# A change to a kernel

A Trainium2 kernel in raw Bass. Each change is traced through the code before it is run; then its result is given, and at the end why.

## The inputs

The reference program's inputs, by name, type and shape:

~~~text
x: float32 [4, 64, 256, 256]
L0_conv_z: float32 [1, 256, 33]
L0_conv_Xw1: float32 [33, 64]
L0_conv_Xb1: float32 [64]
L0_conv_Xw2: float32 [64, 64]
L0_conv_Xb2: float32 [64]
L0_conv_Xw3: float32 [64, 64]
L0_conv_Xb3: float32 [64]
L0_conv_Xwo: float32 [64, 64]
L0_conv_Xfreq: float32 [1, 64]
L0_conv_Yw1: float32 [33, 64]
L0_conv_Yb1: float32 [64]
L0_conv_Yw2: float32 [64, 64]
L0_conv_Yb2: float32 [64]
L0_conv_Yw3: float32 [64, 64]
L0_conv_Yb3: float32 [64]
L0_conv_Ywo: float32 [64, 64]
L0_conv_Yfreq: float32 [1, 64]
L0_conv_bias: float32 [64]
~~~

## The kernel

This version passes the check below.

~~~python
import math
from contextlib import ExitStack
import concourse.bass as bass
from concourse import mybir
F32 = mybir.dt.float32
F32R = mybir.dt.float32r
I32 = mybir.dt.int32
ALU = mybir.AluOpType
ACT = mybir.ActivationFunctionType
AX_X = mybir.AxisListType.X
P = 128
B, C, S = 4, 64, 256
EMB, ORDER = 33, 64
HB = S // P
IMG = HB * S
STRIDE = 9
GROUPS = -(-S // STRIDE)
N_SAMPLES = -(-(B * S * S) // STRIDE)
EPS = 0.01
N_ITER = 5
PAIRS = B // 2
GLEN = S + P
MAGIC = 1.5 * 2.0 ** 23
TWO_PI = 2 * math.pi
PI_HI = 6.28125
PI_MID = math.floor((TWO_PI - PI_HI) * 2.0 ** 21) / 2.0 ** 21
PI_LO = TWO_PI - PI_HI - PI_MID
PI_BELOW = 3.1415925
MIN_DEC = -math.log(0.01) / 1.5
MAX_DEC = -math.log(0.01) / 0.3
UNROLL = 4
X_SLOTS = 4
TROWS = 8
TILES = PAIRS * (P // TROWS)
T_SLOTS = 4
O_SLOTS = 2
UNITS = TROWS // 2
def conv_whiten(nc, x, zt, w1, b1, w2, b2, w3, b3, wo, freq, bias, out):
    g_dram = nc.dram_tensor("filters", [2 * C, GLEN], F32, kind="Internal").ap()
    y_dram = nc.dram_tensor("convolved", [C, P, B * IMG], F32, kind="Internal").ap()
    with ExitStack() as ctx:
        def sb(name, shape, dt=F32):
            return ctx.enter_context(nc.sbuf_tensor(name, shape, dt))
        def sem(name):
            return ctx.enter_context(nc.semaphore(name))
        XW, YW, PW = B * IMG, B * IMG, B * HB * GROUPS * STRIDE
        z_cols = (C + 1) * B * HB * GROUPS
        arena_cols = X_SLOTS * XW + 2 * YW + 2 * PW + z_cols
        arena = sb("arena", [P, arena_cols])
        at = 0
        x_sb = [arena[:, at + k * XW:at + (k + 1) * XW] for k in range(X_SLOTS)]
        at += X_SLOTS * XW
        y_sb = [arena[:, at + k * YW:at + (k + 1) * YW] for k in range(2)]
        at += 2 * YW
        masked = [arena[:, at + k * PW:at + (k + 1) * PW].rearrange("p (i w) -> p i w", i=B * HB)
                  for k in range(2)]
        at += 2 * PW
        z_sb = arena[:, at:at + z_cols].rearrange("p (c s) -> p c s", c=C + 1)
        mask_scratch = [arena[:, at + k * YW:at + (k + 1) * YW] for k in range(3)]
        TW = TROWS * IMG
        t_in = [arena[:, k * TW:(k + 1) * TW] for k in range(T_SLOTS)]
        assert T_SLOTS * TW <= at and O_SLOTS * TW <= z_cols
        t_out = [arena[:, at + k * TW:at + (k + 1) * TW] for k in range(O_SLOTS)]
        mask = sb("mask", [P, B * HB * S])
        hankel = [sb(f"hankel{k}", [P, 2, S]) for k in range(2)]
        tx = [sb(f"tx{k}", [P, S]) for k in range(2)]
        ty_hi = [sb(f"ty_hi{k}", [P, S], F32R) for k in range(2)]
        ty_lo = [sb(f"ty_lo{k}", [P, S], F32R) for k in range(2)]
        v_hi = [sb(f"v_hi{k}", [P, 2 * IMG], F32R) for k in range(2)]
        v_lo = [sb(f"v_lo{k}", [P, 2 * IMG], F32R) for k in range(2)]
        bias_sb = sb("bias_sb", [P, C])
        zt_sb = sb("zt_sb", [EMB, S])
        w1_sb = sb("w1_sb", [EMB, 2 * ORDER])
        w2_sb, w3_sb, wo_sb = (sb(n, [P, P]) for n in ("w2_sb", "w3_sb", "wo_sb"))
        col = sb("col", [P, 4])
        arg, turns, hid = sb("arg", [P, S]), sb("turns", [P, S]), sb("hid", [P, S])
        pos_i, pos, decay = sb("pos_i", [P, S], I32), sb("pos", [P, S]), sb("decay", [P, S])
        chan_i, chan = sb("chan_i", [P, 1], I32), sb("chan", [P, 1])
        rate = sb("rate", [P, 1])
        filt = sb("filt", [P, GLEN])
        ident, ident15, ident_eps = (sb(n, [P, P]) for n in ("ident", "ident15", "ident_eps"))
        halves = sb("halves", [P, P])
        cov, sq = sb("cov", [P, P]), sb("sq", [P, P])
        ym = [sb(f"ym{k}", [P, P]) for k in range(2)]
        zm = [sb(f"zm{k}", [P, P]) for k in range(2)]
        tm = sb("tm", [P, P])
        dmat = sb("dmat", [P, P])
        small = sb("small", [P, 8])
        ps = ctx.enter_context(nc.psum_tensor("ps", [P, 8, S * 2], F32))
        ps_v = [ps[:, 2 * k:2 * k + 2, :] for k in range(2)]
        ps_y = [ps[:, 4 + 2 * k:6 + 2 * k, :] for k in range(2)]
        params_loaded, w_zeroed = sem("params_loaded"), sem("w_zeroed")
        pool_step, ident_ready, mask_ready = sem("pool_step"), sem("ident_ready"), sem("mask_ready")
        pos_ready, f_mm, f_dve, f_sin = sem("pos_ready"), sem("f_mm"), sem("f_dve"), sem("f_sin")
        decay_ready, filt_ready, filt_stored = sem("decay_ready"), sem("filt_ready"), sem("filt_stored")
        x_loaded = [sem(f"x_loaded{k}") for k in range(X_SLOTS)]
        hankel_loaded = [sem(f"hankel_loaded{k}") for k in range(2)]
        flipped, ty_lo_done = sem("flipped"), sem("ty_lo_done")
        v_mm, v_hi_done, v_lo_done = sem("v_mm"), sem("v_hi_done"), sem("v_lo_done")
        y_mm, y_done, masked_done, z_done = sem("y_mm"), sem("y_done"), sem("masked_done"), sem("z_done")
        y_stored = [sem(f"y_stored{k}") for k in range(2)]
        cov_mm, n_mm, n_dve, n_act = sem("cov_mm"), sem("n_mm"), sem("n_dve"), sem("n_act")
        d_ready = sem("d_ready")
        t_loaded = [sem(f"t_loaded{k}") for k in range(T_SLOTS)]
        t_mm = [sem(f"t_mm{u}") for u in range(UNITS)]
        t_act, t_dve = sem("t_act"), sem("t_dve")
        t_stored = [sem(f"t_stored{k}") for k in range(O_SLOTS)]
        def channels(eng, step):
            n = C // UNROLL
            for cc in range(UNROLL):
                step(0, cc)
            with eng.Fori(1, n - 1) as i:
                for cc in range(UNROLL):
                    step(i, cc)
            for cc in range(UNROLL):
                step(n - 1, cc)
        def wait(eng, s, value):
            if not isinstance(value, int) or value > 0:
                eng.wait_ge(s, value)
        def channel(i, cc):
            return i * UNROLL + cc
        def known(i, c):
            return not isinstance(i, int) or 0 <= c < C
        def stored_before(t, k):
            return (t - k % O_SLOTS) * (32 // O_SLOTS)
        def tile_loop(eng, step):
            for k in range(T_SLOTS):
                step(k, k)
            with eng.Fori(1, TILES // T_SLOTS - 1) as j:
                for k in range(T_SLOTS):
                    step(j * T_SLOTS + k, k)
            for k in range(T_SLOTS):
                step(TILES - T_SLOTS + k, k)
        block = ctx.enter_context(nc.Block())
        @block.sync
        def _(sp):
            sp.dma_start(zt_sb[:], zt).then_inc(params_loaded, 16)
            sp.dma_start(w1_sb[:], w1).then_inc(params_loaded, 16)
            for j, v in enumerate((b1, b2, b3, freq)):
                sp.dma_start(col[:, j:j + 1], v).then_inc(params_loaded, 16)
            sp.dma_start(bias_sb[:], bias.to_broadcast([P, C])).then_inc(params_loaded, 16)
            sp.wait_ge(w_zeroed, 3)
            for w_sb, w in ((w2_sb, w2), (w3_sb, w3), (wo_sb, wo)):
                for k in range(2):
                    h = slice(k * ORDER, (k + 1) * ORDER)
                    sp.dma_start(w_sb[h, h], w[h, :]).then_inc(params_loaded, 16)
            def load_x(i, cc, ahead):
                c = channel(i, cc + ahead)
                if not known(i, c):
                    return
                wait(sp, y_done, PAIRS * (c - X_SLOTS) + PAIRS)
                sp.dma_start(x_sb[(cc + ahead) % X_SLOTS], x[bass.ds(c, 1), :, :].rearrange("o p n -> (o p) n")).then_inc(
                    x_loaded[(cc + ahead) % X_SLOTS], 16)
            def load_hankel(i, cc, ahead):
                c = channel(i, cc + ahead)
                if not known(i, c):
                    return
                k = (cc + ahead) % 2
                wait(sp, flipped, c - 1)
                wait(sp, ty_lo_done, c - 1)
                src = bass.AP(tensor=g_dram.tensor, offset=c * GLEN, ap=[[1, P], [C * GLEN, 2], [1, S]])
                sp.dma_start(hankel[k][:], src).then_inc(hankel_loaded[k], 16)
            def store_y(i, cc, behind):
                c = channel(i, cc - behind)
                if not known(i, c):
                    return
                k = (cc - behind) % 2
                wait(sp, y_done, PAIRS * (c + 1))
                sp.dma_start(y_dram[bass.ds(c, 1), :, :].rearrange("o p n -> (o p) n"), y_sb[k]).then_inc(y_stored[k], 16)
            for c in range(X_SLOTS - 1):
                load_x(0, 0, c)
            sp.wait_ge(filt_ready, 1)
            sp.dma_start(g_dram, filt[:]).then_inc(filt_stored, 16)
            sp.wait_ge(filt_stored, 16)
            load_hankel(0, 0, 0)
            load_hankel(0, 0, 1)
            def step(i, cc):
                load_hankel(i, cc, 2)
                load_x(i, cc, X_SLOTS - 1)
                store_y(i, cc, 1)
            channels(sp, step)
            store_y(C // UNROLL - 1, UNROLL, 1)
            for k in range(2):
                sp.wait_ge(y_stored[k], 16 * (C // 2))
            sp.wait_ge(z_done, C)
            sp.wait_ge(y_done, PAIRS * C)
            def load_tile(t, k):
                for b in range(2):
                    src = bass.AP(tensor=y_dram.tensor,
                                  offset=(t - k % PAIRS) * (TROWS * B * IMG // PAIRS) + (k % PAIRS * 2 + b) * IMG,
                                  ap=[[P * B * IMG, C], [B * IMG, TROWS], [1, IMG]])
                    sp.dma_start(t_in[k][b * C:(b + 1) * C, :].rearrange("c (r n) -> c r n", r=TROWS),
                                 src).then_inc(t_loaded[k], 16)
            def store_tile(t, k):
                for b in range(2):
                    dst = bass.AP(tensor=out.tensor,
                                  offset=(t - k % PAIRS) * (TROWS * S // PAIRS) + (k % PAIRS * 2 + b) * C * S * S,
                                  ap=[[S * S, C], [P * S, HB], [1, TROWS * S]])
                    sp.dma_start(dst, t_out[k % O_SLOTS][b * C:(b + 1) * C, :].rearrange(
                        "c (h n) -> c h n", h=HB)).then_inc(t_stored[k % O_SLOTS], 16)
            ahead = T_SLOTS - 1
            def tile(t, k):
                if not isinstance(t, int) or t + ahead < TILES:
                    wait(sp, t_mm[UNITS - 1], t)
                    load_tile(t + ahead, (k + ahead) % T_SLOTS)
                sp.wait_ge(t_act, 2 * t + 2)
                sp.wait_ge(t_dve, 2 * t + 2)
                store_tile(t, k)
            for k in range(ahead):
                load_tile(k, k)
            tile_loop(sp, tile)
            for k in range(O_SLOTS):
                sp.wait_ge(t_stored[k], 32 * (TILES // O_SLOTS))
        @block.gpsimd
        def _(pool):
            n_step = [0]
            def chained(ins):
                n_step[0] += 1
                ins.then_inc(pool_step, 1)
                pool.wait_ge(pool_step, n_step[0])
            for w_sb in (w2_sb, w3_sb, wo_sb):
                nc.gpsimd.memset(w_sb[:], 0.0).then_inc(w_zeroed, 1)
            nc.gpsimd.memset(filt[:], 0.0)
            nc.gpsimd.iota(pos_i[:], pattern=[[-1, S]], base=S - 1, channel_multiplier=0)
            chained(nc.gpsimd.iota(chan_i[:], pattern=[[0, 1]], base=0, channel_multiplier=1))
            nc.gpsimd.tensor_copy(pos[:], pos_i[:])
            nc.gpsimd.tensor_copy(chan[:], chan_i[:]).then_inc(pos_ready, 1)
            idx_i, idx, near = mask_scratch[0].bitcast(I32), mask_scratch[1], mask_scratch[2]
            chained(nc.gpsimd.iota(idx_i.rearrange("p (b h w) -> p b h w", b=B, h=HB),
                                   pattern=[[(S * S) % STRIDE, B], [(S * P) % STRIDE, HB], [1, S]],
                                   base=0, channel_multiplier=S % STRIDE))
            chained(nc.gpsimd.tensor_copy(idx, idx_i))
            chained(nc.gpsimd.tensor_scalar(near, idx, 1.0 / STRIDE, MAGIC, ALU.mult, ALU.add))
            chained(nc.gpsimd.tensor_scalar(near, near, MAGIC, float(STRIDE), ALU.subtract, ALU.mult))
            chained(nc.gpsimd.tensor_tensor(idx, idx, near, ALU.subtract))
            nc.gpsimd.tensor_scalar(mask[:], idx, 0.0, None, ALU.is_equal).then_inc(mask_ready, 1)
            for k in range(2):
                nc.gpsimd.memset(masked[k][:, :, S:], 0.0)
            chained(nc.gpsimd.memset(ident[:], 0.0))
            chained(nc.gpsimd.affine_select(out=ident[:], in_=ident[:], compare_op=ALU.not_equal, fill=1.0,
                                            base=0, pattern=[[-1, P]], channel_multiplier=1))
            nc.gpsimd.tensor_scalar(ident15[:], ident[:], 1.5, None, ALU.mult)
            nc.gpsimd.tensor_scalar(ident_eps[:], ident[:], EPS, None, ALU.mult)
            nc.gpsimd.memset(cov[:], 0.0)
            nc.gpsimd.memset(halves[:], 0.5).then_inc(ident_ready, 1)
            pool.wait_ge(mask_ready, 1)
            nc.gpsimd.memset(z_sb[:, C, :], 1.0).then_inc(ident_ready, 1)
            pool.wait_ge(ident_ready, 2)
            def split_ty(i, cc, ahead):
                c = channel(i, cc + ahead)
                if not known(i, c):
                    return
                k = (cc + ahead) % 2
                wait(pool, flipped, c + 1)
                nc.gpsimd.tensor_tensor(ty_lo[k][:], hankel[k][:, 1, ::-1], ty_hi[k][:].bitcast(F32),
                                        ALU.subtract).then_inc(ty_lo_done, 1)
            def mask_y(i, cc, behind):
                c = channel(i, cc - behind)
                if not known(i, c):
                    return
                k = (cc - behind) % 2
                wait(pool, y_done, PAIRS * (c + 1))
                wait(pool, z_done, c - 1)
                nc.gpsimd.tensor_tensor(masked[k][:, :, 0:S], y_sb[k].rearrange("p (i w) -> p i w", w=S),
                                        mask[:].rearrange("p (i w) -> p i w", w=S),
                                        ALU.mult).then_inc(masked_done, 1)
            split_ty(0, 0, 0)
            def step(i, cc):
                split_ty(i, cc, 1)
                mask_y(i, cc, 1)
            channels(pool, step)
            mask_y(C // UNROLL - 1, UNROLL, 1)
        @block.scalar
        def _(act):
            for layer in range(3):
                act.wait_ge(f_dve, layer + 1)
                nc.scalar.activation(hid[:], arg[:], ACT.Sin).then_inc(f_sin, 1)
            act.wait_ge(f_dve, 4)
            nc.scalar.activation(decay[:], pos[:], ACT.Exp, scale=rate[:]).then_inc(decay_ready, 1)
            def flip(i, cc, ahead):
                c = channel(i, cc + ahead)
                if not known(i, c):
                    return
                k = (cc + ahead) % 2
                act.wait_ge(hankel_loaded[k], 16 * (c // 2 + 1) if isinstance(c, int)
                            else 16 * (i * (UNROLL // 2) + (cc + ahead) // 2 + 1))
                wait(act, v_mm, PAIRS * (c - 1))
                nc.scalar.copy(tx[k][:], hankel[k][:, 0, ::-1])
                wait(act, y_mm, PAIRS * (c - 1))
                wait(act, ty_lo_done, c - 1)
                nc.scalar.copy(ty_hi[k][:], hankel[k][:, 1, ::-1]).then_inc(flipped, 1)
            def round_v(i, cc, pair):
                q = channel(i, cc) * PAIRS + pair
                wait(act, v_mm, q + 1)
                wait(act, y_mm, q - 1)
                nc.scalar.copy(v_hi[pair][:], ps_v[pair].rearrange("p a n -> p (a n)")).then_inc(v_hi_done, 1)
            flip(0, 0, 0)
            def step(i, cc):
                round_v(i, cc, 0)
                flip(i, cc, 1)
                round_v(i, cc, 1)
            channels(act, step)
            act.wait_ge(n_mm, 1)
            nc.scalar.activation(small[:, 1:2], ps[:, 1, 0:1], ACT.Sqrt).then_inc(n_act, 1)
            act.wait_ge(n_act, 1)
            nc.scalar.activation(small[:, 3:4], small[:, 1:2], ACT.Sqrt).then_inc(n_act, 1)
            act.wait_ge(d_ready, 1)
            def tile(t, k):
                for u in (0, 2):
                    act.wait_ge(t_mm[u], t + 1)
                    if u == 0:
                        wait(act, t_stored[k % O_SLOTS], stored_before(t, k))
                    src = ps[:, 2 * u:2 * u + 2, :].rearrange("p r (h w) -> p r h w", h=HB)
                    dst = t_out[k % O_SLOTS].rearrange("p (h r w) -> p r h w", h=HB, r=TROWS)[:, 2 * u:2 * u + 2]
                    nc.scalar.activation(dst, src, ACT.Identity, bias=small[:, 6:7]).then_inc(t_act, 1)
            tile_loop(act, tile)
        @block.vector
        def _(dve):
            step_sem = ctx.enter_context(nc.semaphore("dve_step"))
            n_step = [0]
            def chained(ins):
                n_step[0] += 1
                ins.then_inc(step_sem, 1)
                dve.wait_ge(step_sem, n_step[0])
            dve.wait_ge(params_loaded, 16 * 13)
            for layer in range(3):
                dve.wait_ge(f_mm, layer + 1)
                chained(nc.vector.tensor_scalar(arg[:], ps[:, 0, 0:S], col[:, layer:layer + 1], col[:, 3:4],
                                                ALU.add, ALU.mult))
                chained(nc.vector.tensor_scalar(turns[:], arg[:], 1.0 / TWO_PI, MAGIC, ALU.mult, ALU.add))
                chained(nc.vector.tensor_scalar(turns[:], turns[:], MAGIC, None, ALU.subtract))
                for part in (PI_HI, PI_MID, PI_LO):
                    chained(nc.vector.scalar_tensor_tensor(arg[:], turns[:], -part, arg[:], ALU.mult, ALU.add))
                nc.vector.tensor_scalar(arg[:], arg[:], PI_BELOW, -PI_BELOW, ALU.min, ALU.max).then_inc(f_dve, 1)
                dve.wait_ge(f_sin, layer + 1)
            dve.wait_ge(pos_ready, 1)
            step = (MAX_DEC - MIN_DEC) / (C - 1)
            chained(nc.vector.tensor_scalar(rate[0:C, :], chan[0:C, :], -step, -MIN_DEC, ALU.mult, ALU.add))
            chained(nc.vector.tensor_scalar(rate[C:P, :], chan[C:P, :], -step, C * step - MIN_DEC, ALU.mult, ALU.add))
            nc.vector.tensor_scalar(rate[:], rate[:], 1.0 / (S - 1), None, ALU.mult).then_inc(f_dve, 1)
            dve.wait_ge(decay_ready, 1)
            chained(nc.vector.tensor_scalar(decay[0:C, :], decay[0:C, :], 1.0 / (2 * S), None, ALU.mult))
            dve.wait_ge(f_mm, 4)
            nc.vector.tensor_tensor(filt[:, 0:S], ps[:, 0, 0:S], decay[:], ALU.mult).then_inc(filt_ready, 1)
            def split_v(i, cc, pair):
                q = channel(i, cc) * PAIRS + pair
                wait(dve, v_hi_done, q + 1)
                nc.vector.tensor_tensor(v_lo[pair][:], ps_v[pair].rearrange("p a n -> p (a n)"),
                                        v_hi[pair][:].bitcast(F32), ALU.subtract).then_inc(v_lo_done, 1)
            def finish_y(i, cc, pair):
                c = channel(i, cc)
                if not known(i, c):
                    return
                q = c * PAIRS + pair
                if pair == 0:
                    stored = 16 * (c // 2) if isinstance(c, int) else 16 * (i * (UNROLL // 2) + cc // 2)
                    wait(dve, y_stored[cc % 2], stored)
                    wait(dve, masked_done, c - 1)
                wait(dve, y_mm, q + 1)
                half = slice(pair * 2 * IMG, (pair + 1) * 2 * IMG)
                nc.vector.scalar_tensor_tensor(y_sb[cc % 2][:, half], x_sb[cc % X_SLOTS][:, half],
                                               bias_sb[:, bass.ds(c, 1)],
                                               ps_y[pair].rearrange("p a n -> p (a n)"),
                                               ALU.mult, ALU.add).then_inc(y_done, 1)
            def sum_masked(i, cc, behind):
                c = channel(i, cc - behind)
                if not known(i, c):
                    return
                wait(dve, masked_done, c + 1)
                nc.vector.tensor_reduce(z_sb[:, bass.ds(c, 1), :].rearrange("p o s -> p (o s)"),
                                        masked[(cc - behind) % 2].rearrange("p i (j u) -> p (i j) u", u=STRIDE),
                                        AX_X, ALU.add).then_inc(z_done, 1)
            def step(i, cc):
                split_v(i, cc, 0)
                finish_y(i, cc - 1, 1)
                sum_masked(i, cc, 2)
                split_v(i, cc, 1)
                finish_y(i, cc, 0)
            channels(dve, step)
            last = C // UNROLL - 1
            finish_y(last, UNROLL - 1, 1)
            sum_masked(last, UNROLL, 2)
            sum_masked(last, UNROLL + 1, 2)
            dve.wait_ge(cov_mm, 1)
            for k in range(2):
                h = slice(k * C, (k + 1) * C)
                chained(nc.vector.scalar_tensor_tensor(cov[h, h], ps[h, 0, 0:C], 1.0 / N_SAMPLES,
                                                       ident_eps[h, h], ALU.mult, ALU.add))
            nc.vector.tensor_scalar(small[:, 5:6], ps[:, 0, C:C + 1], 1.0 / N_SAMPLES, None, ALU.mult)
            chained(nc.vector.tensor_tensor(sq[:], cov[:], cov[:], ALU.mult))
            nc.vector.tensor_reduce(small[:, 0:1], sq[:], AX_X, ALU.add).then_inc(n_dve, 1)
            dve.wait_ge(n_act, 1)
            chained(nc.vector.reciprocal(small[:, 2:3], small[:, 1:2]))
            nc.vector.tensor_scalar(ym[0][:], cov[:], small[:, 2:3], None, ALU.mult).then_inc(n_dve, 1)
            dve.wait_ge(n_act, 2)
            chained(nc.vector.reciprocal(small[:, 4:5], small[:, 3:4]))
            n = 1
            for it in range(N_ITER):
                if it == 0:
                    nc.vector.scalar_tensor_tensor(tm[:], ym[0][:], -0.5, ident15[:], ALU.mult, ALU.add
                                                   ).then_inc(n_dve, 1)
                else:
                    n += 1
                    dve.wait_ge(n_mm, n)
                    nc.vector.scalar_tensor_tensor(tm[:], ps[:, 1, 0:P], -0.5, ident15[:], ALU.mult, ALU.add
                                                   ).then_inc(n_dve, 1)
                a = (it + 1) % 2
                if it < N_ITER - 1:
                    n += 1
                    dve.wait_ge(n_mm, n)
                    nc.vector.tensor_copy(ym[a][:], ps[:, 2, 0:P])
                    nc.vector.tensor_copy(zm[a][:], ps[:, 3, 0:P]).then_inc(n_dve, 1)
                else:
                    n += 1
                    dve.wait_ge(n_mm, n)
                    nc.vector.tensor_scalar(dmat[:], ps[:, 3, 0:P], small[:, 4:5], None, ALU.mult).then_inc(n_dve, 1)
            dve.wait_ge(n_mm, n + 1)
            nc.vector.tensor_scalar(small[:, 6:7], ps[:, 1, 0:1], -1.0, None, ALU.mult).then_inc(d_ready, 1)
            dve.wait_ge(d_ready, 1)
            def tile(t, k):
                for u in (1, 3):
                    dve.wait_ge(t_mm[u], t + 1)
                    if u == 1:
                        wait(dve, t_stored[k % O_SLOTS], stored_before(t, k))
                    src = ps[:, 2 * u:2 * u + 2, :].rearrange("p r (h w) -> p r h w", h=HB)
                    dst = t_out[k % O_SLOTS].rearrange("p (h r w) -> p r h w", h=HB, r=TROWS)[:, 2 * u:2 * u + 2]
                    nc.vector.tensor_scalar(dst, src, small[:, 6:7], None, ALU.add).then_inc(t_dve, 1)
            tile_loop(dve, tile)
        @block.tensor
        def _(pe):
            mm = nc.tensor.matmul
            pe.wait_ge(params_loaded, 16 * 13)
            mm(ps[:, 0, 0:S], w1_sb[:], zt_sb[:], start=True, stop=True).then_inc(f_mm, 1)
            for layer, w_sb in enumerate((w2_sb, w3_sb, wo_sb)):
                pe.wait_ge(f_sin, layer + 1)
                mm(ps[:, 0, 0:S], w_sb[:], hid[:], start=True, stop=True).then_inc(f_mm, 1)
            pe.wait_ge(filt_ready, 1)
            def make_v(i, cc, pair):
                c = channel(i, cc)
                if not known(i, c):
                    return
                q = c * PAIRS + pair
                if pair == 0:
                    k = cc % X_SLOTS
                    pe.wait_ge(x_loaded[k], 16 * (c // X_SLOTS + 1) if isinstance(c, int)
                               else 16 * (i + cc // X_SLOTS + 1))
                    wait(pe, flipped, c + 1)
                wait(pe, v_lo_done, q - 1)
                xs = x_sb[cc % X_SLOTS].rearrange("p (b h w) -> p b h w", b=B, h=HB)
                for im in range(2):
                    for m in range(HB):
                        cols = slice(m * P, (m + 1) * P)
                        for kb in range(HB):
                            last = mm(ps_v[pair][:, im, m * S + kb * P:(m + 1) * S],
                                      xs[:, pair * 2 + im, kb, cols], tx[cc % 2][:, 0:S - kb * P],
                                      start=(kb == 0), stop=(kb == HB - 1))
                last.then_inc(v_mm, 1)
            def make_y(i, cc, pair):
                q = channel(i, cc) * PAIRS + pair
                wait(pe, v_lo_done, q + 1)
                if pair == 0:
                    wait(pe, ty_lo_done, channel(i, cc) + 1)
                wait(pe, y_done, q - 1)
                hi = v_hi[pair][:].rearrange("p (a m h) -> p a m h", a=2, m=HB)
                lo = v_lo[pair][:].rearrange("p (a m h) -> p a m h", a=2, m=HB)
                t_hi, t_lo = ty_hi[cc % 2], ty_lo[cc % 2]
                for im in range(2):
                    for m in range(HB):
                        rows = slice(m * P, (m + 1) * P)
                        for kb in range(HB):
                            o = ps_y[pair][:, im, m * S + kb * P:(m + 1) * S]
                            w = slice(0, S - kb * P)
                            mm(o, hi[:, im, kb, rows], t_hi[:, w], start=(kb == 0), stop=False)
                            mm(o, hi[:, im, kb, rows], t_lo[:, w], start=False, stop=False)
                            last = mm(o, lo[:, im, kb, rows], t_hi[:, w], start=False, stop=(kb == HB - 1))
                last.then_inc(y_mm, 1)
            make_v(0, 0, 0)
            def step(i, cc):
                make_v(i, cc, 1)
                make_y(i, cc, 0)
                make_v(i, cc + 1, 0)
                make_y(i, cc, 1)
            channels(pe, step)
            pe.wait_ge(z_done, C)
            pe.wait_ge(ident_ready, 2)
            pe.wait_ge(v_lo_done, PAIRS * C)
            slots = B * HB * GROUPS
            for s in range(slots):
                for k in range(2):
                    last = mm(ps[k * C:(k + 1) * C, 0, 0:C + 1], z_sb[:, 0:C, s], z_sb[:, :, s],
                              start=(s == 0), stop=(s == slots - 1))
            last.then_inc(cov_mm, 1)
            pe.wait_ge(n_dve, 1)
            mm(ps[:, 1, 0:1], halves[:], small[:, 0:1], start=True, stop=True).then_inc(n_mm, 1)
            n = 2
            for it in range(N_ITER):
                a = it % 2
                zz = ident if it == 0 else zm[a]
                if it > 0:
                    n += 1
                    pe.wait_ge(n_dve, n)
                    mm(ps[:, 1, 0:P], zz[:], ym[a][:], start=True, stop=True).then_inc(n_mm, 1)
                n += 1
                pe.wait_ge(n_dve, n)
                if it < N_ITER - 1:
                    mm(ps[:, 2, 0:P], ym[a][:], tm[:], start=True, stop=True)
                mm(ps[:, 3, 0:P], tm[:], zz[:], start=True, stop=True).then_inc(n_mm, 1)
            pe.wait_ge(n_dve, n + 1)
            mm(ps[:, 1, 0:1], dmat[:], small[:, 5:6], start=True, stop=True).then_inc(n_mm, 1)
            pe.wait_ge(d_ready, 1)
            def tile(t, k):
                pe.wait_ge(t_loaded[k], (t - k) * (32 // T_SLOTS) + 32)
                for u in range(4):
                    wait(pe, t_dve if u % 2 else t_act, 2 * (t - 1) + 1 + u // 2 if not (isinstance(t, int) and t == 0) else 0)
                    for r in range(2):
                        row = 2 * u + r
                        last = mm(ps[:, row, :], dmat[:], t_in[k][:, row * IMG:(row + 1) * IMG],
                                  start=True, stop=True)
                    last.then_inc(t_mm[u], 1)
            tile_loop(pe, tile)
def kernel(**inputs):
    import numpy as np
    import concourse.bacc as bacc
    from concourse.bass_utils import run_bass_kernel_spmd
    a = {k: np.asarray(v) for k, v in inputs.items()}
    x = a["x"].reshape(B, C, HB, P, S).transpose(1, 3, 0, 2, 4).reshape(C, P, B * IMG)
    def both(name, axis):
        pair = [a[f"L0_conv_{n}{name}"] for n in "XY"]
        return np.concatenate([v.reshape(-1, 1) if v.size == ORDER else v for v in pair], axis=axis)
    arrays = {
        "x": x,
        "zt": a["L0_conv_z"][0, ::-1, :].T,
        "w1": both("w1", 1), "b1": both("b1", 0), "w2": both("w2", 0), "b2": both("b2", 0),
        "w3": both("w3", 0), "b3": both("b3", 0), "wo": both("wo", 0), "freq": both("freq", 0),
        "bias": a["L0_conv_bias"].reshape(1, C),
    }
    arrays = {k: np.ascontiguousarray(v) for k, v in arrays.items()}
    nc = bacc.Bacc("TRN2", target_bir_lowering=False, num_devices=1)
    aps = [nc.dram_tensor(k, v.shape, mybir.dt.from_np(v.dtype), kind="ExternalInput").ap()
           for k, v in arrays.items()]
    out = nc.dram_tensor("out", [B, C, S, S], F32, kind="ExternalOutput").ap()
    conv_whiten(nc, *aps, out)
    r = run_bass_kernel_spmd(nc, [arrays], core_ids=[0])
    return r.results[0]["out"]
~~~

## The check

Each version is built for the chip and then run in the instruction-level simulator with its race detector on. The run must end, and the outputs must be finite and agree with the reference within bounds. A version can fail by a data race, a semaphore race, a deadlock, NaN or inf, wrong values, a read of memory that it has not written, or a refusal by the build. The simulator fills memory that was never written with NaN and refuses most reads of bytes that still belong to an earlier tile. The race detector takes semaphore waits and drains, with what follows from them, as order. Queue order serves between TensorE's matmuls and transposes, except in the row-tile case below; on another engine it does not order a compute instruction's write after an earlier compute instruction's read, whatever the distance. It also counts as data races, when nothing orders them, two engines on one PSUM bank and 32-partition quadrant, reads included; two matmuls from different row tiles of one tiling mode into one bank and quadrant; and two Pool instructions in which different Q7 cores both read or both write the same 16 partitions, the cores being counted from each operand's start partition. A wait on an engine's compute instruction covers its earlier compute instructions. Most reads of SBUF or PSUM bytes last written under another tensor's name are refused, padding included.

## Change 1, to the kernel above

~~~diff
--- before.py
+++ after.py
@@ -63,11 +63,14 @@
         t_out = [arena[:, at + k * TW:at + (k + 1) * TW] for k in range(O_SLOTS)]
         mask = sb("mask", [P, B * HB * S])
         hankel = [sb(f"hankel{k}", [P, 2, S]) for k in range(2)]
-        tx = [sb(f"tx{k}", [P, S]) for k in range(2)]
-        ty_hi = [sb(f"ty_hi{k}", [P, S], F32R) for k in range(2)]
-        ty_lo = [sb(f"ty_lo{k}", [P, S], F32R) for k in range(2)]
-        v_hi = [sb(f"v_hi{k}", [P, 2 * IMG], F32R) for k in range(2)]
-        v_lo = [sb(f"v_lo{k}", [P, 2 * IMG], F32R) for k in range(2)]
+        t_hi = [sb(f"t_hi{k}", [P, 2, S], F32R) for k in range(2)]
+        t_lo = [sb(f"t_lo{k}", [P, 2, S], F32R) for k in range(2)]
+        t_f32 = [sb(f"t_f32{k}", [P, 2, P]) for k in range(2)]
+        x_hi = [sb(f"x_hi{k}", [P, B, S], F32R) for k in range(2)]
+        x_lo = [sb(f"x_lo{k}", [P, B, S], F32R) for k in range(2)]
+        v_hi = [sb(f"v_hi{k}", [P, 2, S], F32R) for k in range(2)]
+        v_lo = [sb(f"v_lo{k}", [P, 2, S], F32R) for k in range(2)]
+        v_f32 = [sb(f"v_f32{k}", [P, 2, S]) for k in range(2)]
         bias_sb = sb("bias_sb", [P, C])
         zt_sb = sb("zt_sb", [EMB, S])
         w1_sb = sb("w1_sb", [EMB, 2 * ORDER])
@@ -79,7 +82,7 @@
         rate = sb("rate", [P, 1])
         filt = sb("filt", [P, GLEN])
         ident, ident15, ident_eps = (sb(n, [P, P]) for n in ("ident", "ident15", "ident_eps"))
-        halves = sb("halves", [P, P])
+        halves, twice, sums = sb("halves", [P, P]), sb("twice", [P, P]), sb("sums", [P, C + 1])
         cov, sq = sb("cov", [P, P]), sb("sq", [P, P])
         ym = [sb(f"ym{k}", [P, P]) for k in range(2)]
         zm = [sb(f"zm{k}", [P, P]) for k in range(2)]
@@ -95,12 +98,13 @@
         decay_ready, filt_ready, filt_stored = sem("decay_ready"), sem("filt_ready"), sem("filt_stored")
         x_loaded = [sem(f"x_loaded{k}") for k in range(X_SLOTS)]
         hankel_loaded = [sem(f"hankel_loaded{k}") for k in range(2)]
-        flipped, ty_lo_done = sem("flipped"), sem("ty_lo_done")
+        flipped, t_lo_done = sem("flipped"), sem("t_lo_done")
+        x_hi_done, x_lo_done = sem("x_hi_done"), sem("x_lo_done")
         v_mm, v_hi_done, v_lo_done = sem("v_mm"), sem("v_hi_done"), sem("v_lo_done")
         y_mm, y_done, masked_done, z_done = sem("y_mm"), sem("y_done"), sem("masked_done"), sem("z_done")
         y_stored = [sem(f"y_stored{k}") for k in range(2)]
         cov_mm, n_mm, n_dve, n_act = sem("cov_mm"), sem("n_mm"), sem("n_dve"), sem("n_act")
-        d_ready = sem("d_ready")
+        sums_ready, d_ready = sem("sums_ready"), sem("d_ready")
         t_loaded = [sem(f"t_loaded{k}") for k in range(T_SLOTS)]
         t_mm = [sem(f"t_mm{u}") for u in range(UNITS)]
         t_act, t_dve = sem("t_act"), sem("t_dve")
@@ -131,6 +135,8 @@
                     step(j * T_SLOTS + k, k)
             for k in range(T_SLOTS):
                 step(TILES - T_SLOTS + k, k)
+        def row_block_0(slot):
+            return x_sb[slot].rearrange("p (b h w) -> p b h w", b=B, h=HB)[:, :, 0, :]
         block = ctx.enter_context(nc.Block())
         @block.sync
         def _(sp):
@@ -157,7 +163,7 @@
                     return
                 k = (cc + ahead) % 2
                 wait(sp, flipped, c - 1)
-                wait(sp, ty_lo_done, c - 1)
+                wait(sp, t_lo_done, c - 1)
                 src = bass.AP(tensor=g_dram.tensor, offset=c * GLEN, ap=[[1, P], [C * GLEN, 2], [1, S]])
                 sp.dma_start(hankel[k][:], src).then_inc(hankel_loaded[k], 16)
             def store_y(i, cc, behind):
@@ -241,19 +247,21 @@
                                             base=0, pattern=[[-1, P]], channel_multiplier=1))
             nc.gpsimd.tensor_scalar(ident15[:], ident[:], 1.5, None, ALU.mult)
             nc.gpsimd.tensor_scalar(ident_eps[:], ident[:], EPS, None, ALU.mult)
+            for k in range(2):
+                nc.gpsimd.tensor_copy(twice[0:C, k * C:(k + 1) * C], ident[0:C, 0:C])
             nc.gpsimd.memset(cov[:], 0.0)
             nc.gpsimd.memset(halves[:], 0.5).then_inc(ident_ready, 1)
             pool.wait_ge(mask_ready, 1)
             nc.gpsimd.memset(z_sb[:, C, :], 1.0).then_inc(ident_ready, 1)
             pool.wait_ge(ident_ready, 2)
-            def split_ty(i, cc, ahead):
+            def split_x(i, cc, ahead):
                 c = channel(i, cc + ahead)
                 if not known(i, c):
                     return
                 k = (cc + ahead) % 2
-                wait(pool, flipped, c + 1)
-                nc.gpsimd.tensor_tensor(ty_lo[k][:], hankel[k][:, 1, ::-1], ty_hi[k][:].bitcast(F32),
-                                        ALU.subtract).then_inc(ty_lo_done, 1)
+                wait(pool, x_hi_done, c + 1)
+                nc.gpsimd.tensor_tensor(x_lo[k][:], row_block_0((cc + ahead) % X_SLOTS),
+                                        x_hi[k][:].bitcast(F32), ALU.subtract).then_inc(x_lo_done, 1)
             def mask_y(i, cc, behind):
                 c = channel(i, cc - behind)
                 if not known(i, c):
@@ -264,9 +272,9 @@
                 nc.gpsimd.tensor_tensor(masked[k][:, :, 0:S], y_sb[k].rearrange("p (i w) -> p i w", w=S),
                                         mask[:].rearrange("p (i w) -> p i w", w=S),
                                         ALU.mult).then_inc(masked_done, 1)
-            split_ty(0, 0, 0)
+            split_x(0, 0, 0)
             def step(i, cc):
-                split_ty(i, cc, 1)
+                split_x(i, cc, 1)
                 mask_y(i, cc, 1)
             channels(pool, step)
             mask_y(C // UNROLL - 1, UNROLL, 1)
@@ -284,24 +292,35 @@
                 k = (cc + ahead) % 2
                 act.wait_ge(hankel_loaded[k], 16 * (c // 2 + 1) if isinstance(c, int)
                             else 16 * (i * (UNROLL // 2) + (cc + ahead) // 2 + 1))
+                wait(act, y_mm, PAIRS * (c - 1))
+                wait(act, t_lo_done, c - 1)
+                nc.scalar.copy(t_f32[k][:], hankel[k][:, :, :P - 1:-1])
+                nc.scalar.copy(t_hi[k][:], hankel[k][:, :, ::-1]).then_inc(flipped, 1)
+            def round_x(i, cc, ahead):
+                c = channel(i, cc + ahead)
+                if not known(i, c):
+                    return
+                k = (cc + ahead) % X_SLOTS
+                act.wait_ge(x_loaded[k], 16 * (c // X_SLOTS + 1) if isinstance(c, int)
+                            else 16 * (i + (cc + ahead) // X_SLOTS + 1))
                 wait(act, v_mm, PAIRS * (c - 1))
-                nc.scalar.copy(tx[k][:], hankel[k][:, 0, ::-1])
-                wait(act, y_mm, PAIRS * (c - 1))
-                wait(act, ty_lo_done, c - 1)
-                nc.scalar.copy(ty_hi[k][:], hankel[k][:, 1, ::-1]).then_inc(flipped, 1)
+                nc.scalar.copy(x_hi[(cc + ahead) % 2][:], row_block_0(k)).then_inc(x_hi_done, 1)
             def round_v(i, cc, pair):
                 q = channel(i, cc) * PAIRS + pair
                 wait(act, v_mm, q + 1)
                 wait(act, y_mm, q - 1)
-                nc.scalar.copy(v_hi[pair][:], ps_v[pair].rearrange("p a n -> p (a n)")).then_inc(v_hi_done, 1)
+                nc.scalar.copy(v_f32[pair][:], ps_v[pair][:, :, S:2 * S])
+                nc.scalar.copy(v_hi[pair][:], ps_v[pair][:, :, 0:S]).then_inc(v_hi_done, 1)
+            round_x(0, 0, 0)
             flip(0, 0, 0)
             def step(i, cc):
+                round_x(i, cc, 1)
                 round_v(i, cc, 0)
                 flip(i, cc, 1)
                 round_v(i, cc, 1)
             channels(act, step)
             act.wait_ge(n_mm, 1)
-            nc.scalar.activation(small[:, 1:2], ps[:, 1, 0:1], ACT.Sqrt).then_inc(n_act, 1)
+            nc.scalar.activation(small[:, 1:2], ps[:, 0, 0:1], ACT.Sqrt).then_inc(n_act, 1)
             act.wait_ge(n_act, 1)
             nc.scalar.activation(small[:, 3:4], small[:, 1:2], ACT.Sqrt).then_inc(n_act, 1)
             act.wait_ge(d_ready, 1)
@@ -345,8 +364,16 @@
             def split_v(i, cc, pair):
                 q = channel(i, cc) * PAIRS + pair
                 wait(dve, v_hi_done, q + 1)
-                nc.vector.tensor_tensor(v_lo[pair][:], ps_v[pair].rearrange("p a n -> p (a n)"),
+                nc.vector.tensor_tensor(v_lo[pair][:], ps_v[pair][:, :, 0:S],
                                         v_hi[pair][:].bitcast(F32), ALU.subtract).then_inc(v_lo_done, 1)
+            def split_t(i, cc, ahead):
+                c = channel(i, cc + ahead)
+                if not known(i, c):
+                    return
+                k = (cc + ahead) % 2
+                wait(dve, flipped, c + 1)
+                nc.vector.tensor_tensor(t_lo[k][:], hankel[k][:, :, ::-1], t_hi[k][:].bitcast(F32),
+                                        ALU.subtract).then_inc(t_lo_done, 1)
             def finish_y(i, cc, pair):
                 c = channel(i, cc)
                 if not known(i, c):
@@ -370,9 +397,11 @@
                 nc.vector.tensor_reduce(z_sb[:, bass.ds(c, 1), :].rearrange("p o s -> p (o s)"),
                                         masked[(cc - behind) % 2].rearrange("p i (j u) -> p (i j) u", u=STRIDE),
                                         AX_X, ALU.add).then_inc(z_done, 1)
+            split_t(0, 0, 0)
             def step(i, cc):
                 split_v(i, cc, 0)
                 finish_y(i, cc - 1, 1)
+                split_t(i, cc, 1)
                 sum_masked(i, cc, 2)
                 split_v(i, cc, 1)
                 finish_y(i, cc, 0)
@@ -382,11 +411,13 @@
             sum_masked(last, UNROLL, 2)
             sum_masked(last, UNROLL + 1, 2)
             dve.wait_ge(cov_mm, 1)
+            nc.vector.tensor_copy(sums[0:C, :], ps[0:C, 0, 0:C + 1]).then_inc(sums_ready, 1)
+            dve.wait_ge(cov_mm, 2)
             for k in range(2):
                 h = slice(k * C, (k + 1) * C)
-                chained(nc.vector.scalar_tensor_tensor(cov[h, h], ps[h, 0, 0:C], 1.0 / N_SAMPLES,
+                chained(nc.vector.scalar_tensor_tensor(cov[h, h], ps[h, 1, 0:C], 1.0 / N_SAMPLES,
                                                        ident_eps[h, h], ALU.mult, ALU.add))
-            nc.vector.tensor_scalar(small[:, 5:6], ps[:, 0, C:C + 1], 1.0 / N_SAMPLES, None, ALU.mult)
+            nc.vector.tensor_scalar(small[:, 5:6], ps[:, 1, C:C + 1], 1.0 / N_SAMPLES, None, ALU.mult)
             chained(nc.vector.tensor_tensor(sq[:], cov[:], cov[:], ALU.mult))
             nc.vector.tensor_reduce(small[:, 0:1], sq[:], AX_X, ALU.add).then_inc(n_dve, 1)
             dve.wait_ge(n_act, 1)
@@ -435,45 +466,35 @@
                 pe.wait_ge(f_sin, layer + 1)
                 mm(ps[:, 0, 0:S], w_sb[:], hid[:], start=True, stop=True).then_inc(f_mm, 1)
             pe.wait_ge(filt_ready, 1)
-            def make_v(i, cc, pair):
-                c = channel(i, cc)
-                if not known(i, c):
-                    return
-                q = c * PAIRS + pair
-                if pair == 0:
-                    k = cc % X_SLOTS
-                    pe.wait_ge(x_loaded[k], 16 * (c // X_SLOTS + 1) if isinstance(c, int)
-                               else 16 * (i + cc // X_SLOTS + 1))
-                    wait(pe, flipped, c + 1)
-                wait(pe, v_lo_done, q - 1)
-                xs = x_sb[cc % X_SLOTS].rearrange("p (b h w) -> p b h w", b=B, h=HB)
+            def toeplitz(o, hi, lo, block1, k, f):
                 for im in range(2):
                     for m in range(HB):
                         cols = slice(m * P, (m + 1) * P)
-                        for kb in range(HB):
-                            last = mm(ps_v[pair][:, im, m * S + kb * P:(m + 1) * S],
-                                      xs[:, pair * 2 + im, kb, cols], tx[cc % 2][:, 0:S - kb * P],
-                                      start=(kb == 0), stop=(kb == HB - 1))
-                last.then_inc(v_mm, 1)
+                        wide = o[:, im, m * S:(m + 1) * S]
+                        mm(wide, hi[:, im, cols], t_hi[k][:, f, :], start=True, stop=False)
+                        mm(wide, hi[:, im, cols], t_lo[k][:, f, :], start=False, stop=False)
+                        mm(wide, lo[:, im, cols], t_hi[k][:, f, :], start=False, stop=False)
+                        last = mm(o[:, im, m * S + P:(m + 1) * S], block1[:, im, cols], t_f32[k][:, f, :],
+                                  start=False, stop=True)
+                return last
+            def make_v(i, cc, pair):
+                c = channel(i, cc)
+                if not known(i, c):
+                    return
+                q = c * PAIRS + pair
+                if pair == 0:
+                    wait(pe, x_lo_done, c + 1)
+                    wait(pe, t_lo_done, c + 1)
+                wait(pe, v_lo_done, q - 1)
+                images = slice(pair * 2, pair * 2 + 2)
+                toeplitz(ps_v[pair], x_hi[cc % 2][:, images, :], x_lo[cc % 2][:, images, :],
+                         x_sb[cc % X_SLOTS].rearrange("p (b h w) -> p b h w", b=B, h=HB)[:, images, 1, :],
+                         cc % 2, 0).then_inc(v_mm, 1)
             def make_y(i, cc, pair):
                 q = channel(i, cc) * PAIRS + pair
                 wait(pe, v_lo_done, q + 1)
-                if pair == 0:
-                    wait(pe, ty_lo_done, channel(i, cc) + 1)
                 wait(pe, y_done, q - 1)
-                hi = v_hi[pair][:].rearrange("p (a m h) -> p a m h", a=2, m=HB)
-                lo = v_lo[pair][:].rearrange("p (a m h) -> p a m h", a=2, m=HB)
-                t_hi, t_lo = ty_hi[cc % 2], ty_lo[cc % 2]
-                for im in range(2):
-                    for m in range(HB):
-                        rows = slice(m * P, (m + 1) * P)
-                        for kb in range(HB):
-                            o = ps_y[pair][:, im, m * S + kb * P:(m + 1) * S]
-                            w = slice(0, S - kb * P)
-                            mm(o, hi[:, im, kb, rows], t_hi[:, w], start=(kb == 0), stop=False)
-                            mm(o, hi[:, im, kb, rows], t_lo[:, w], start=False, stop=False)
-                            last = mm(o, lo[:, im, kb, rows], t_hi[:, w], start=False, stop=(kb == HB - 1))
-                last.then_inc(y_mm, 1)
+                toeplitz(ps_y[pair], v_hi[pair], v_lo[pair], v_f32[pair], cc % 2, 1).then_inc(y_mm, 1)
             make_v(0, 0, 0)
             def step(i, cc):
                 make_v(i, cc, 1)
@@ -486,12 +507,13 @@
             pe.wait_ge(v_lo_done, PAIRS * C)
             slots = B * HB * GROUPS
             for s in range(slots):
-                for k in range(2):
-                    last = mm(ps[k * C:(k + 1) * C, 0, 0:C + 1], z_sb[:, 0:C, s], z_sb[:, :, s],
-                              start=(s == 0), stop=(s == slots - 1))
+                last = mm(ps[0:C, 0, 0:C + 1], z_sb[:, 0:C, s], z_sb[:, :, s],
+                          start=(s == 0), stop=(s == slots - 1))
             last.then_inc(cov_mm, 1)
+            pe.wait_ge(sums_ready, 1)
+            mm(ps[:, 1, 0:C + 1], twice[0:C, :], sums[0:C, :], start=True, stop=True).then_inc(cov_mm, 1)
             pe.wait_ge(n_dve, 1)
-            mm(ps[:, 1, 0:1], halves[:], small[:, 0:1], start=True, stop=True).then_inc(n_mm, 1)
+            mm(ps[:, 0, 0:1], halves[:], small[:, 0:1], start=True, stop=True).then_inc(n_mm, 1)
             n = 2
             for it in range(N_ITER):
                 a = it % 2
~~~

### Trace

1. Hunks in order.
- Buffers: `tx`, `ty_*` become `t_hi`, `t_lo` [P,2,256] F32R, `t_f32` [P,2,128], `x_hi`, `x_lo` [P,4,256] F32R, `v_hi`, `v_lo`, `v_f32` [P,2,256].
- New `twice` [P,P], `sums` [P,65].
- Semaphores `t_lo_done`, `x_hi_done`, `x_lo_done`, `sums_ready`.
- `row_block_0`: h=0 rows of an x slot.
- `load_hankel` waits on `t_lo_done`.
- Pool: two copies into `twice`; `split_x` replaces `split_ty`.
- ACT: new `flip`, `round_x`, two-copy `round_v`; Sqrt reads bank 0.
- DVE: `split_v` narrowed, `split_t`, copy into `sums`, covariance read from bank 1.
- PE: `toeplitz`, new waits, one covariance group, duplication matmul into bank 1, norm matmul into bank 0.

2. SBUF space, bytes per partition. GROUPS=29, XW=YW=2048, PW=8·29·9=2088, z_cols=65·232=15080. Arena 8192+4096+4176+15080=31544 floats = 126176. `mask` 8192, `hankel` 4096. New: t_hi 4096, t_lo 4096, t_f32 2048, x_hi 8192, x_lo 8192, v_hi, v_lo, v_f32 4096 each: 38912. Rest: bias 256, zt 1024, w1 512, w2/w3/wo 1536, six [P,S] 6144, filt 1536, twelve earlier [P,P] plus `twice` 6656, sums 260, small tensors under 100: about 18000. Total about 195400, roughly 191 KiB, under the approximately 208 KiB that the Trainium skill's "SBUF — State Buffer" gives as usable. It fits.

3. Is `x_hi[k]` overwritten while still read? `round_x` for c=2 writes `x_hi[0]` after `wait(act, v_mm, PAIRS * (c - 1))` = 2, both `make_v` of channel 0. Pool's read of `x_hi[0]` in `split_x(0)` precedes them through `wait(pe, x_lo_done, c + 1)`. For c=63, v_mm≥124 covers channel 61. Closed.

4. Is `x_lo[k]` overwritten while PE reads it? `split_x` waits `x_hi_done, c + 1`, and that copy waited v_mm≥2(c−1), covering channel c−2's reads. The removed `x_loaded` wait of PE is replaced by the chain x_loaded → round_x → x_hi_done → split_x → x_lo_done → PE. Slot reuse: `load_x` waits y_done≥2(c−4)+2, which follows y_mm and so all earlier reads of that slot. The loop count for cc=3, ahead=1: c=4i+4, slot 0, 16·(i+2), equal to c//4+1. Agreed.

5. `t_f32`, `t_hi`, `t_lo`, `hankel`. `flip(c)` waits y_mm≥2(c−1) and t_lo_done≥c−1. For c=2, y_mm≥2 is `make_y(0,1)`, after both `make_v` of channel 0 in PE order, so the dropped `v_mm` wait is covered. `t_f32` is written before the copy that increments `flipped`; a wait on a compute instruction covers the engine's earlier compute instructions. `split_t` waits flipped≥c+1, PE waits t_lo_done≥c+1. `load_hankel` waits both counts at c−1, covering both readers of slot k. The slice `:P - 1:-1` runs 255 down to 128, 128 elements, the first P columns of the flipped filter, matching the old `tx[:, 0:S - kb * P]` for kb=1.

6. `v_f32`, `v_hi` and the `ps_v` banks. `round_v` waits v_mm≥q+1 and y_mm≥q−1, the last PE read of `v_*[pair]`. DVE's read of `v_hi` at q−2 precedes `make_y(q−2)` through v_lo_done. Both ACT reads of the banks finish before `split_v` through `v_hi_done`. `make_v(q)` waits v_lo_done≥q−1 before rewriting the banks. No two engines meet on a bank.

7. Deadlock? ACT: round_x0, flip0, round_x1 (no v_mm wait), round_v(0,0) needs v_mm 1: PE needs x_lo 1 (Pool, from x_hi 1) and t_lo 1 (DVE `split_t(0,0,0)`). flip1 has zero waits besides the load. Step 1: round_x2 needs v_mm 2, `make_v(0,1)`, unblocked. round_v(1,0) needs v_mm 3: `make_v(1,0)` needs x_lo 2, t_lo 2 (DVE step 0 after split_v(0,0), needing flipped 2), after `make_y(0,0)` needing v_lo 1. General step c: DVE `split_t(c+1)` needs flip(c+1), needing y_mm≥2c, `make_y(c−1,1)`, needing v_lo 2c from DVE step c−1. round_x(c+1) needs `make_v(c−1,1)`. Pool `split_x(c+1)` precedes `mask_y(c−1)`, which needs y_done 2c, from finish_y(c−1,1), placed before `split_t`. `make_v(c+1,0)` sits before `make_y(c,1)` and needs t_lo c+2, x_lo c+2, neither depending on it. No cycle; channel 64 is skipped by `known`.

8. Values of `toeplitz`. For each im, m: start clears the bank's bits, writes 256 columns, two adds, then block 1 adds into the upper 128 columns whose bits are set. The m=1 start comes after m=0's group is finished. In V, m=0 holds block 0 (columns 0:S) and m=1 holds block 1 (S:2S), matching `v_hi/v_lo` and `v_f32`. f=0 for V, f=1 for Y as before. Precision is the three-term split already used for Y. `hi[:, im, cols]` on a tensor handle and on an AP both give [128,128].

9. Covariance and norm banks. Group into `ps[0:C, 0]`; DVE copies after cov_mm≥1; PE waits `sums_ready`, writes bank 1 with `twice[0:C,:].T @ sums`, giving both halves. Bank 1 is free through `v_lo_done, PAIRS * C`. DVE reads bank 1 after cov_mm≥2, a monotone wait with two ordered increments. The norm matmul into bank 0 follows n_dve≥1, after the `sums` copy. ACT reads bank 0 after n_mm≥1; the next write there follows d_ready, downstream of n_act. `twice[C:P]` and `sums[C:P]` are never read.

10. The new Pool copies and their neighbours. After `chained(affine_select...)` Pool issues with no wait between: `tensor_scalar(ident15[:], ident[:]...)`, `tensor_scalar(ident_eps[:], ident[:]...)`, then `tensor_copy(twice[0:C, ...], ident[0:C, 0:C])` twice. The write to `ident` is ordered by the chained wait. Do different cores read the same partitions? All operands start at partition 0, so partitions 16k..16k+15 fall to core k in each instruction: cores 0–7 for the full reads, cores 0–3 for the 64-partition ones, same assignment. The two writes to `twice` both start at partition 0, disjoint columns, same cores. The Trainium skill's "GPSIMD Engine Reference" warns only of partitions handled by a different core. PE reads `twice` after `ident_ready, 2`, whose increments come from later Pool instructions. Closed.

11. Operand legality. `split_x` on Pool has SBUF operands only, with an F32R output as `split_ty` had. `split_t` on DVE has two SBUF inputs starting at partition 0 and a reversed step; F32R output as in `split_v`. One accumulation group now mixes F32R and F32 matmuls; each matmul has matched operand types (`block1` F32 with `t_f32` F32). The Trainium skill does not say that such mixing is refused. `sums` copy reads PSUM at 64 partitions from 0, legal. Semaphores grow by three.

12. Same-engine write after read on DVE/ACT: `t_lo[k]` is read only by PE; `sums` written once; `small[:, 1:2]` unchanged. `split_v` rewriting `v_lo` follows v_hi_done, behind y_mm≥q−1.

13. Weighing. No fault was followed to a failure. The riskiest new access is PE's direct read of `x_sb` and `x_hi` without its own load wait, closed by `wait(pe, x_lo_done, c + 1)` through the chain in step 4. Residual risks are a builder refusal over the mixed group and tolerance in V. The forecast is a pass.

Verdict before the run: it passes the check (chance of passing: 80 in 100).

### Result

The version passed the check.

## Why change 1 passed

A near version failed with a data race:

~~~text
PsumBankConflict: PSUM bank conflict (core 0): DVE READ(ps) and the earlier Activation READ(ps) both use PSUM bank 0, partitions 0-31, and nothing orders them: the earlier instruction is Activation instruction #10 and engine DVE is only synchronized with Activation instructions through #9.
Prior Instruction I-568 : ACT TensorCopy out=[dt.float32@v_f320_set:[[512, 128], [1, 512]]] in=[dt.float32@ps_set+256:[[4096, 128], [512, 2], [1, 256]]]  update:S[v_f32_done]++1
[cut]
~~~

From that version to this one:

~~~diff
--- before.py
+++ after.py
@@ -102,5 +102,4 @@
         x_hi_done, x_lo_done = sem("x_hi_done"), sem("x_lo_done")
         v_mm, v_hi_done, v_lo_done = sem("v_mm"), sem("v_hi_done"), sem("v_lo_done")
-        v_f32_done = sem("v_f32_done")
         y_mm, y_done, masked_done, z_done = sem("y_mm"), sem("y_done"), sem("masked_done"), sem("z_done")
         y_stored = [sem(f"y_stored{k}") for k in range(2)]
@@ -311,6 +310,6 @@
                 wait(act, v_mm, q + 1)
                 wait(act, y_mm, q - 1)
+                nc.scalar.copy(v_f32[pair][:], ps_v[pair][:, :, S:2 * S])
                 nc.scalar.copy(v_hi[pair][:], ps_v[pair][:, :, 0:S]).then_inc(v_hi_done, 1)
-                nc.scalar.copy(v_f32[pair][:], ps_v[pair][:, :, S:2 * S]).then_inc(v_f32_done, 1)
             round_x(0, 0, 0)
             flip(0, 0, 0)
@@ -488,5 +487,4 @@
                     wait(pe, t_lo_done, c + 1)
                 wait(pe, v_lo_done, q - 1)
-                wait(pe, v_f32_done, q - 1)
                 images = slice(pair * 2, pair * 2 + 2)
                 toeplitz(ps_v[pair], x_hi[cc % 2][:, images, :], x_lo[cc % 2][:, images, :],
@@ -496,5 +494,4 @@
                 q = channel(i, cc) * PAIRS + pair
                 wait(pe, v_lo_done, q + 1)
-                wait(pe, v_f32_done, q + 1)
                 wait(pe, y_done, q - 1)
                 toeplitz(ps_y[pair], v_hi[pair], v_lo[pair], v_f32[pair], cc % 2, 1).then_inc(y_mm, 1)
~~~

The tightest place is the `ps_v` banks, read by two engines. `ps_v[pair]` holds one image per bank, with columns 0:S and S:2S in the same bank. `round_v` on ACT reads both halves, and `split_v` on DVE reads `ps_v[pair][:, :, 0:S]`.

The rule, applied in the message and stated in the Trainium skill's "PSUM — Partial Sum Buffer": two engines on one bank and quadrant collide, read against read, even at disjoint columns.

The order of the two copies keeps it right. `nc.scalar.copy(v_f32[pair][:], ps_v[pair][:, :, S:2 * S])` comes first, and the `v_hi` copy after it carries `.then_inc(v_hi_done, 1)`. By the check's rule a wait on a compute instruction covers that engine's earlier compute instructions, so `wait(dve, v_hi_done, q + 1)` covers both reads. PE inherits the cover through `wait(pe, v_lo_done, q + 1)` and `wait(pe, v_lo_done, q - 1)`.

The near version put the `v_f32` copy after the increment, under `v_f32_done`, which only PE waited on. The message names that copy, I-568, reading `ps_set+256` with `update:S[v_f32_done]++1`, as Activation instruction #10, while DVE was synchronized only through #9, which in that version's `round_v` is the `v_hi` copy issued just before it. The DVE reader is cut from the message and follows from the code: `split_v` for pair 0 is the only DVE read of bank 0 in the channel loop. The original kernel had a single copy, which itself incremented `v_hi_done`.

The trace in hindsight. Step 6 decided it: "Both ACT reads of the banks finish before `split_v` through `v_hi_done`", the exact order that the near version broke. Recounted in step 2: arena 31544 floats, 126176 bytes, new buffers 38912, thirteen [P,P] tiles 6656, total near 195400. Step 11 left the mixed F32R and F32 group open for lack of a stated rule; the result shows that the build accepts it and that the three-term split in V is within tolerance. A chip run of either point is not run.

To carry over. When one PSUM evacuation is split into two copies on an engine and another engine reads the same bank, check that the semaphore the second engine waits on is incremented by the last copy, since disjoint columns of one bank and quadrant still conflict.
